# Norm and routing stage: query/key weight splitting moved to GpSimd and spread over two more unrolled units, tail reordered, and the wait for the shared-expert stores moved into the attention stage

A Trainium2 kernel in raw Bass, reviewed for correctness before it was run.

## The reference

~~~python
import numpy as np
import jax
import jax.numpy as jnp
def _softmax(x, axis=-1):
    return jax.nn.softmax(x, axis=axis)
def _gelu(x):
    return jax.nn.gelu(x, approximate=True)
def _silu(x):
    return jax.nn.silu(x)
def _sigmoid(x):
    return jax.nn.sigmoid(x)
def _layernorm(x, axis=-1, eps=1e-05):
    m = jnp.mean(x, axis=axis, keepdims=True)
    v = jnp.var(x, axis=axis, keepdims=True)
    return (x - m) / jnp.sqrt(v + eps)
def _scatter_add(tgt, idx, src, axis=0):
    return tgt.at[idx].add(src)
def _segment_sum(src, seg, n):
    return jax.ops.segment_sum(src, seg, n)
kernel_name = 'mk_prb_d1_jaxref_r4_6aeeba'
def setup_inputs(seed: int=0):
    np.random.seed(seed)
    _w = jnp.asarray
    def _L0_attn_setup():
        import jax, jax.numpy as jnp
        import numpy as np
        D_MODEL, D_K, D_V, H = (256, 64, 64, 16)
        B, N = (2, 512)
        key = jax.random.key(seed)
        ks = jax.random.split(key, 5)
        y = jax.random.normal(ks[0], (B, N, D_MODEL), dtype=jnp.float32)
        Wq = 0.001 * jax.random.normal(ks[1], (H * D_K, D_MODEL), dtype=jnp.float32)
        Wk = 0.001 * jax.random.normal(ks[2], (H * D_K, D_MODEL), dtype=jnp.float32)
        Wv = 0.001 * jax.random.normal(ks[3], (H * D_V, D_MODEL), dtype=jnp.float32)
        Wo = 0.001 * jax.random.normal(ks[4], (D_MODEL, H * D_V), dtype=jnp.float32)
        bq = jnp.zeros((H * D_K,), jnp.float32)
        bk = jnp.zeros((H * D_K,), jnp.float32)
        bv = jnp.zeros((H * D_V,), jnp.float32)
        bo = jnp.zeros((D_MODEL,), jnp.float32)
        return {'y': y, 'Wq': Wq, 'bq': bq, 'Wk': Wk, 'bk': bk, 'Wv': Wv, 'bv': bv, 'Wo': Wo, 'bo': bo}
    _L0_attn_in = _L0_attn_setup()
    def _L0_ffn_setup():
        import jax, jax.numpy as jnp
        import numpy as np
        B, S, D = (1, 512, 256)
        E, K, F = (64, 8, 192)
        SF = 192
        C = 128
        ROUTED_SCALE = 1.0
        def _moe_forward(x, router_w, w_gate, w_up, w_down, ws_gate_up, ws_down):
            T = x.shape[0]
            logits = x.astype(jnp.float32) @ router_w.T
            probs = jax.nn.softmax(logits, axis=-1)
            topk_w, topk_ids = jax.lax.top_k(probs, K)
            topk_w = topk_w / jnp.sum(topk_w, axis=-1, keepdims=True)
            topk_w = topk_w.astype(x.dtype)
            N = T * K
            flat_e = topk_ids.reshape(-1)
            flat_w = topk_w.reshape(-1)
            tok = jnp.arange(N) // K
            onehot = flat_e[:, None] == jnp.arange(E)[None, :]
            pos = jnp.cumsum(onehot, axis=0)[jnp.arange(N), flat_e] - 1
            valid = pos < C
            idx = jnp.where(valid, flat_e * C + pos, E * C)
            x_buf = jnp.zeros((E * C + 1, x.shape[1]), x.dtype).at[idx].set(x[tok])
            xb = x_buf[:E * C].reshape(E, C, -1)
            g = jnp.einsum('ecd,edf->ecf', xb, w_gate)
            u = jnp.einsum('ecd,edf->ecf', xb, w_up)
            h = jax.nn.silu(g) * u
            y = jnp.einsum('ecf,efd->ecd', h, w_down).reshape(E * C, -1)
            safe = jnp.where(valid, idx, 0)
            contrib = y[safe] * (flat_w * valid.astype(flat_w.dtype))[:, None]
            routed = jax.ops.segment_sum(contrib, tok, num_segments=T)
            routed = routed * ROUTED_SCALE
            gu = x @ ws_gate_up
            sg, su = (gu[:, :SF], gu[:, SF:])
            shared = jax.nn.silu(sg) * su @ ws_down
            return routed + shared
        key = jax.random.key(seed)
        ks = jax.random.split(key, 7)
        w = 0.02
        return {'hidden_states': jax.random.normal(ks[0], (B, S, D), jnp.float32), 'router_w': jax.random.normal(ks[1], (E, D), jnp.float32) * w, 'w_gate': jax.random.normal(ks[2], (E, D, F), jnp.float32) * w, 'w_up': jax.random.normal(ks[3], (E, D, F), jnp.float32) * w, 'w_down': jax.random.normal(ks[4], (E, F, D), jnp.float32) * w, 'ws_gate_up': jax.random.normal(ks[5], (D, 2 * SF), jnp.float32) * w, 'ws_down': jax.random.normal(ks[6], (SF, D), jnp.float32) * w}
    _L0_ffn_in = _L0_ffn_setup()
    _d = {'L0_attn_y': _L0_attn_in['y'], 'L0_attn_Wq': _L0_attn_in['Wq'], 'L0_attn_bq': _L0_attn_in['bq'], 'L0_attn_Wk': _L0_attn_in['Wk'], 'L0_attn_bk': _L0_attn_in['bk'], 'L0_attn_Wv': _L0_attn_in['Wv'], 'L0_attn_bv': _L0_attn_in['bv'], 'L0_attn_Wo': _L0_attn_in['Wo'], 'L0_attn_bo': _L0_attn_in['bo'], 'L0_ffn_router_w': _L0_ffn_in['router_w'], 'L0_ffn_w_gate': _L0_ffn_in['w_gate'], 'L0_ffn_w_up': _L0_ffn_in['w_up'], 'L0_ffn_w_down': _L0_ffn_in['w_down'], 'L0_ffn_ws_gate_up': _L0_ffn_in['ws_gate_up'], 'L0_ffn_ws_down': _L0_ffn_in['ws_down']}
    _x0 = _d['L0_attn_y']
    _d['L0_attn_y'] = jax.random.normal(jax.random.fold_in(jax.random.key(seed), 1), (8, 1024, 256), dtype=_x0.dtype)
    del _x0
    return _d
def reference(L0_attn_y, L0_attn_Wq, L0_attn_bq, L0_attn_Wk, L0_attn_bk, L0_attn_Wv, L0_attn_bv, L0_attn_Wo, L0_attn_bo, L0_ffn_router_w, L0_ffn_w_gate, L0_ffn_w_up, L0_ffn_w_down, L0_ffn_ws_gate_up, L0_ffn_ws_down):
    def _L0_attn_ref(y, Wq, bq, Wk, bk, Wv, bv, Wo, bo):
        import jax, jax.numpy as jnp
        import numpy as np
        D_MODEL, D_K, D_V, H = (256, 64, 64, 16)
        B, N = (2, 512)
        b_s, n, _ = y.shape
        scale = 1.0 / np.sqrt(D_K).astype(np.float32)
        q = (jnp.einsum('bnd,ed->bne', y, Wq) + bq).reshape(b_s, n, H, D_K).transpose(0, 2, 1, 3)
        k = (jnp.einsum('bnd,ed->bne', y, Wk) + bk).reshape(b_s, n, H, D_K).transpose(0, 2, 1, 3)
        v = (jnp.einsum('bnd,ed->bne', y, Wv) + bv).reshape(b_s, n, H, D_V).transpose(0, 2, 1, 3)
        att = jnp.einsum('bhqd,bhkd->bhqk', q, k) * scale
        att = jax.nn.softmax(att, axis=-1)
        out = jnp.einsum('bhqk,bhkd->bhqd', att, v)
        out = out.transpose(0, 2, 1, 3).reshape(b_s, n, H * D_V)
        out = jnp.einsum('bne,de->bnd', out, Wo) + bo
        return out
    def _L0_ffn_ref(hidden_states, router_w, w_gate, w_up, w_down, ws_gate_up, ws_down):
        import jax, jax.numpy as jnp
        import numpy as np
        B, S, D = (1, 512, 256)
        E, K, F = (64, 8, 192)
        SF = 192
        C = 128
        ROUTED_SCALE = 1.0
        def _moe_forward(x, router_w, w_gate, w_up, w_down, ws_gate_up, ws_down):
            T = x.shape[0]
            logits = x.astype(jnp.float32) @ router_w.T
            probs = jax.nn.softmax(logits, axis=-1)
            topk_w, topk_ids = jax.lax.top_k(probs, K)
            topk_w = topk_w / jnp.sum(topk_w, axis=-1, keepdims=True)
            topk_w = topk_w.astype(x.dtype)
            N = T * K
            flat_e = topk_ids.reshape(-1)
            flat_w = topk_w.reshape(-1)
            tok = jnp.arange(N) // K
            onehot = flat_e[:, None] == jnp.arange(E)[None, :]
            pos = jnp.cumsum(onehot, axis=0)[jnp.arange(N), flat_e] - 1
            valid = pos < C
            idx = jnp.where(valid, flat_e * C + pos, E * C)
            x_buf = jnp.zeros((E * C + 1, x.shape[1]), x.dtype).at[idx].set(x[tok])
            xb = x_buf[:E * C].reshape(E, C, -1)
            g = jnp.einsum('ecd,edf->ecf', xb, w_gate)
            u = jnp.einsum('ecd,edf->ecf', xb, w_up)
            h = jax.nn.silu(g) * u
            y = jnp.einsum('ecf,efd->ecd', h, w_down).reshape(E * C, -1)
            safe = jnp.where(valid, idx, 0)
            contrib = y[safe] * (flat_w * valid.astype(flat_w.dtype))[:, None]
            routed = jax.ops.segment_sum(contrib, tok, num_segments=T)
            routed = routed * ROUTED_SCALE
            gu = x @ ws_gate_up
            sg, su = (gu[:, :SF], gu[:, SF:])
            shared = jax.nn.silu(sg) * su @ ws_down
            return routed + shared
        b, s, d = hidden_states.shape
        x = hidden_states.reshape(-1, d)
        out = _moe_forward(x, router_w, w_gate, w_up, w_down, ws_gate_up, ws_down)
        return out.reshape(b, s, d)
    x = L0_attn_y
    xn = _layernorm(x, axis=-1)
    x = x + _L0_attn_ref(xn, L0_attn_Wq, L0_attn_bq, L0_attn_Wk, L0_attn_bk, L0_attn_Wv, L0_attn_bv, L0_attn_Wo, L0_attn_bo) + _L0_ffn_ref(xn, L0_ffn_router_w, L0_ffn_w_gate, L0_ffn_w_up, L0_ffn_w_down, L0_ffn_ws_gate_up, L0_ffn_ws_down)
    return x
_drawn_inputs = setup_inputs
def setup_inputs(seed=0):
    import zlib
    import numpy as np
    out = dict(_drawn_inputs(seed))
    spreads = {'L0_attn_bq': (0.0, 2.0),
     'L0_attn_bk': (0.0, 2.0),
     'L0_attn_bv': (0.0, 0.8),
     'L0_attn_bo': (0.0, 0.1)}
    factors = {'L0_attn_Wq': 200.0,
     'L0_attn_Wk': 64.0,
     'L0_attn_Wv': 64.0,
     'L0_attn_Wo': 8.0,
     'L0_ffn_router_w': 8.0,
     'L0_ffn_w_gate': 8.0,
     'L0_ffn_w_up': 8.0,
     'L0_ffn_w_down': 8.0,
     'L0_ffn_ws_gate_up': 3.865,
     'L0_ffn_ws_down': 3.873}
    for name, (base, spread) in spreads.items():
        noise = np.random.default_rng([zlib.crc32(name.encode()), seed]).standard_normal(out[name].shape)
        drawn = base * np.exp(spread * noise) if base else spread * noise
        out[name] = jnp.asarray(drawn.astype(out[name].dtype))
    for name, factor in factors.items():
        out[name] = (out[name] * factor).astype(out[name].dtype)
    return out
~~~

## The kernel before

This version passed the check below.

Parts that the change does not touch are left out, as marked.

~~~python
from contextlib import ExitStack
import concourse.bass as bass
from concourse import mybir
F32 = mybir.dt.float32
F32R = mybir.dt.float32r
BF16 = mybir.dt.bfloat16
U32 = mybir.dt.uint32
ALU = mybir.AluOpType
ACT = mybir.ActivationFunctionType
AX = mybir.AxisListType.X
P = 128
B, N, D = 8, 1024, 256
T = B * N
H, DK = 16, 64
HD = H * DK
PAIRS = H // 2
NP = B * PAIRS
E, TOPK, F, C = 64, 8, 192, 128
F2 = F - P
KD = D // P
TILES = T // P
KT = N // P
ROW = D + E
EPS = 1e-5
SCALE = float(DK) ** -0.5
HALF = 512
UNIT = 4
UNITS = TILES // UNIT
HIGH, LOW = 0, 1
DMA = 16
def alone(engine, met, *waits):
    waits = [(sem, v if isinstance(v, int) else engine.to_reg(v)) for sem, v in waits]
    engine.wait_ge(*met)
    for sem, value in waits:
# ... lines 35 to 39 left out
def norm_stage(nc, ctx, io, keep):
    def sb(name, shape, dt=F32):
        return ctx.enter_context(nc.sbuf_tensor(name, shape, dt))
    def sem(name):
        return ctx.enter_context(nc.semaphore(name))
# ... lines 45 to 92 left out
    wv_in = sem("wv_in")
    w_high = sem("w_high")
    w_low = sem("w_low")
    w_stored = sem("w_stored")
    ws_high = sem("ws_high")
    ws_low = sem("ws_low")
# ... lines 99 to 117 left out
    silu_ready = sem("silu_ready")
    hidden_ready = (sem("hidden0_ready"), sem("hidden1_ready"))
    hid_high = sem("hid_high")
    hid_low = sem("hid_low")
    down_filled = sem("down_filled")
    shared_ready = sem("shared_ready")
    v_filled = sem("v_filled")
    v_copied = sem("v_copied")
    normed_stored = sem("normed_stored")
    xt_stored = sem("xt_stored")
    weight_stored = sem("weight_stored")
    v_stored = sem("v_stored")
    shared_stored = sem("shared_stored")
    pads_stored = sem("pads_stored")
    rest_zero = sem("rest_zero")
    consts = sem("t_consts")
    x_v = io["x"].rearrange("(u t p) d -> u p t d", p=P, t=UNIT)
    rows_v = io["rows"][0:T, :].rearrange("(u t p) d -> u p t d", p=P, t=UNIT)
    moe_v = io["moe"][0:T, :].rearrange("(u t p) d -> u p t d", p=P, t=UNIT)
    block = ctx.enter_context(nc.Block())
    @block.sync
    def _(sp):
        def load_weights(n):
            if n:
                sp.wait_ge(w_low, n)
            sp.dma_start(wv32[:], io[("wv", "wq", "wk")[n]].rearrange("(k p) e -> p k e", p=P)).then_inc(wv_in, DMA)
        def store_weights(n):
            sp.wait_ge(w_high, n + 1)
            sp.wait_ge(w_low, n + 1)
            for part in range(2):
                for k in range(KD):
                    sp.dma_start(io["wqk"][:, :, n - 1, part, k, :].rearrange("h p c -> p h c"),
                                 f32(wqk[:, part, k, :]).rearrange("p (h c) -> p h c", c=P)
                                 ).then_inc(w_stored, DMA)
        sp.dma_start(x_in[:, 0], x_v[0]).then_inc(x_loaded, DMA)
        sp.dma_start(router[:], io["router"].rearrange("(k p) e -> p k e", p=P)).then_inc(weights_in, DMA)
        sp.dma_start(ws_gu32[:], io["ws_gu"].rearrange("(k p) e -> p k e", p=P)).then_inc(weights_in, DMA)
        sp.dma_start(ws_d0[:], io["ws_d"][0:P, :]).then_inc(weights_in, DMA)
        for half in (slice(0, F2), slice(F2, P)):
            sp.dma_start(ws_d1[half, :], io["ws_d"][P:F, :]).then_inc(weights_in, DMA)
        load_weights(0)
        sp.wait_ge(x_loaded, DMA)
        sp.dma_start(x_in[:, 1], x_v[1]).then_inc(x_loaded, DMA)
        def unit(i, par, ahead):
# ... lines 162 to 167 left out
            def after(sem, per_unit, *wait):
                if known(u, 1):
                    sp.wait_ge(*wait)
                else:
                    alone(sp, (x_loaded, DMA), (sem, DMA * per_unit * u), wait)
            after(normed_stored, 1, normed_ready, u + 1)
            sp.dma_start(rows_v[one, :, :, 0:D].rearrange("o p t d -> (o p) t d"), normed[:, par]
                         ).then_inc(normed_stored, DMA)
            after(xt_stored, 4, xt_lows, u + 1)
            for part, tile in ((HIGH, xt_high), (LOW, xt_low)):
                for k in range(KD):
                    sp.dma_start(io["xt"][bass.ds(i, 1), :, part, k, par * HALF:(par + 1) * HALF]
                                 .rearrange("o p c -> (o p) c"), f32(tile[:, par, k, :])).then_inc(xt_stored, DMA)
            after(weight_stored, 1, weight_ready, u + 1)
            sp.dma_start(rows_v[one, :, :, D:ROW].rearrange("o p t d -> (o p) t d"), weight[:, par]
                         ).then_inc(weight_stored, DMA)
            for t in range(UNIT):
                if t == 1 and not known(u, 1):
                    store_shared(i - 1 if par == 0 else i, 1 - par)
                if t == 0:
                    after(v_stored, UNIT, v_copied, (u * UNIT + t) * 2 + 2)
                else:
                    sp.wait_ge(v_copied, (u * UNIT + t) * 2 + 2)
                sp.dma_start(io["v"][bass.ds(i * PAIRS, PAIRS), :, par * UNIT + t, :].rearrange("h p c -> p h c"),
                             values[:, par, t, :].rearrange("p (h c) -> p h c", c=P)).then_inc(v_stored, DMA)
        def store_shared(i, par):
            u = i * 2 + par
            if known(u, 1):
                sp.wait_ge(shared_ready, 2 * u + 2)
            else:
                alone(sp, (x_loaded, DMA), (shared_stored, DMA * u), (shared_ready, 2 * u + 2))
            sp.dma_start(moe_v[bass.ds(u, 1)].rearrange("o p t d -> (o p) t d"), shared[:, par]).then_inc(shared_stored, DMA)
        load_weights(1)
        unit(0, 0, True)
        store_weights(1)
        load_weights(2)
        sp.wait_ge(zeros_set, 1)
        sp.dma_start(io["rows"][T:T + C, :], zeros[:]).then_inc(pads_stored, DMA)
        sp.dma_start(io["moe"][T:T + C, :], zeros[:, 0:D]).then_inc(pads_stored, DMA)
        unit(0, 1, True)
        store_weights(2)
        with sp.Fori(1, UNITS // 2 - 1) as i:
            unit(i, 0, True)
            unit(i, 1, True)
        unit(UNITS // 2 - 1, 0, False)
        sp.wait_ge(w_stored, DMA * 8)
        load_tokens(sp, io, keep, 0, 0)
        load_tokens(sp, io, keep, 0, 1)
        load_weights_of(sp, io, keep, 0, 0)
        load_weights_of(sp, io, keep, 1, 1)
        unit(UNITS // 2 - 1, 1, False)
        store_shared(UNITS // 2 - 1, 1)
        sp.wait_ge(pads_stored, DMA * 2)
        sp.wait_ge(normed_stored, DMA * UNITS)
        sp.wait_ge(xt_stored, DMA * 4 * UNITS)
        sp.wait_ge(weight_stored, DMA * UNITS)
        sp.wait_ge(v_stored, DMA * UNIT * UNITS)
        sp.wait_ge(shared_stored, DMA * UNITS)
    @block.gpsimd
    def _(pool):
        nc.gpsimd.memset(zeros[:], 0.0).then_inc(zeros_set, 1)
        nc.gpsimd.memset(minus_half[:], -0.5).then_inc(ready, 1)
        nc.gpsimd.memset(ident[:], 0.0).then_inc(ready, 1)
        pool.wait_ge(ready, 2)
        nc.gpsimd.affine_select(out=ident[:], in_=ident[:], compare_op=ALU.not_equal, fill=1.0, base=0,
                                pattern=[[-1, P]], channel_multiplier=1).then_inc(ready, 1)
        def power(v):
            pool.wait_ge(var_ready, v + 1)
            nc.gpsimd.tensor_tensor(rstd0[:], var_out[:], minus_half[:], ALU.pow).then_inc(pow_ready, 1)
        def low_part(v, par):
            pool.wait_ge(xt_highs, v + 1)
            if not known(v, 2):
                pool.wait_ge(xt_stored, DMA * 4 * (v - 1))
            for k in range(KD):
                last = nc.gpsimd.tensor_tensor(xt_low[:, par, k, :], xt32[:, par, k, :], f32(xt_high[:, par, k, :]),
                                               ALU.subtract)
            last.then_inc(xt_lows, 1)
        def unit(i, par, more):
            u = i * 2 + par
            if more:
                power(u + 1)
            pool.wait_ge(chosen_ready, u + 1)
            nc.gpsimd.tensor_copy(masks[:, bass.ds(u * UNIT, UNIT), :], chosen[:]).then_inc(mask_kept, 1)
            if more:
                low_part(u + 1, 1 - par)
            pool.wait_ge(silu_ready, u + 1)
            nc.gpsimd.tensor_tensor(hidden1[:], up_rest[:], silu[0:F2, 1, :], ALU.mult).then_inc(hidden_ready[1], 1)
            pool.wait_ge(hid_high, 2 * u + 1)
            nc.gpsimd.tensor_tensor(hid0[:, LOW], hidden0[:], f32(hid0[:, HIGH]), ALU.subtract).then_inc(hid_low, 1)
            pool.wait_ge(hid_high, 2 * u + 2)
            nc.gpsimd.tensor_tensor(hid1[0:F2, :], hidden1[:], f32(hid1[0:F2, :]), ALU.subtract).then_inc(hid_low, 1)
        def table_constants():
            nc.gpsimd.memset(upto[:], 1.0).then_inc(consts, 1)
            nc.gpsimd.memset(steps[:], 0.0).then_inc(consts, 1)
            pool.wait_ge(consts, 2)
            nc.gpsimd.affine_select(out=upto[:], in_=upto[:], compare_op=ALU.is_ge, fill=0.0, base=0,
                                    pattern=[[1, P]], channel_multiplier=-1).then_inc(consts, 1)
            nc.gpsimd.memset(steps[:, 0, TILES:P], 1.0).then_inc(consts, 1)
            nc.gpsimd.memset(steps[:, 1, TILES:TILES + 1], 1.0).then_inc(consts, 1)
            nc.gpsimd.iota(reach[:], pattern=[[1, P]], base=0, channel_multiplier=0,
                           allow_small_or_imprecise_dtypes=True).then_inc(consts, 1)
            nc.gpsimd.iota(slot_f[:], pattern=[[1, 1]], base=0, channel_multiplier=1,
                           allow_small_or_imprecise_dtypes=True).then_inc(consts, 1)
            nc.gpsimd.iota(pad_row[:], pattern=[[1, 1]], base=T, channel_multiplier=1,
                           allow_small_or_imprecise_dtypes=True).then_inc(consts, 1)
            nc.gpsimd.iota(expert_i[:], pattern=[[1, E]], base=0, channel_multiplier=0,
                           allow_small_or_imprecise_dtypes=True).then_inc(consts, 1)
        power(0)
        low_part(0, 0)
        unit(0, 0, True)
        unit(0, 1, True)
        table_constants()
        with pool.Fori(1, UNITS // 2 - 1) as i:
            unit(i, 0, True)
            unit(i, 1, True)
        unit(UNITS // 2 - 1, 0, True)
        unit(UNITS // 2 - 1, 1, False)
    @block.scalar
    def _(act):
        def weight_high(n):
            act.wait_ge(wv_in, DMA * (n + 1))
            if n == 2:
                act.wait_ge(w_stored, DMA * 4)
            nc.scalar.copy((wv if n == 0 else wqk)[:, HIGH], wv32[:]).then_inc(w_high, 1)
        def shared_high():
            act.wait_ge(weights_in, DMA * 5)
            nc.scalar.copy(ws_gu[:, HIGH], ws_gu32[:]).then_inc(ws_high, 1)
            nc.scalar.copy(wd0[:, HIGH], ws_d0[:])
            nc.scalar.copy(wd1[:, HIGH], ws_d1[:]).then_inc(ws_high, 1)
        def copy_xt(v, par):
            act.wait_ge(xt_filled, v + 1)
# ... lines 299 to 306 left out
        def unit(i, par, more, weights=None):
# ... lines 308 to 315 left out
            def one_plus_exp(c, rows):
                bank = down_ps if c else gate_ps
                act.wait_ge(gu_filled, 2 * u + c + 1)
                if not known(u, 1):
# ... lines 320 to 327 left out
            values_out(0, 2)
            if not known(u, 1):
                shared_out(u - 1, 1 - par)
            one_plus_exp(1, F2)
            values_out(2, 5)
            if more:
                copy_xt(u + 1, 1 - par)
            values_out(5, 8)
            act.wait_ge(hidden_ready[0], u + 1)
            if not known(u, 1):
                act.wait_ge(down_filled, 2 * u)
            nc.scalar.copy(hid0[:, HIGH], hidden0[:]).then_inc(hid_high, 1)
            if weights:
                weight_high(weights)
            if more:
                router_exp(u + 1)
            act.wait_ge(hidden_ready[1], u + 1)
            nc.scalar.copy(hid1[F2:P, :], hidden1[:])
            nc.scalar.copy(hid1[0:F2, :], hidden1[:]).then_inc(hid_high, 1)
        def shared_out(v, par):
            if not known(v, 2):
                act.wait_ge(shared_stored, DMA * (v - 1))
            for n in range(2):
                act.wait_ge(down_filled, 2 * v + n + 1)
                nc.scalar.copy(shared[:, par, 2 * n:2 * n + 2, :],
                               psum[:, n, :].rearrange("p (t d) -> p t d", d=D)).then_inc(shared_ready, 1)
        copy_xt(0, 0)
        shared_high()
        weight_high(0)
        router_exp(0)
        unit(0, 0, True, 1)
        unit(0, 1, True, 2)
        with act.Fori(1, UNITS // 2 - 1) as i:
            unit(i, 0, True)
            unit(i, 1, True)
        unit(UNITS // 2 - 1, 0, True)
        unit(UNITS // 2 - 1, 1, False)
        shared_out(UNITS - 1, 1)
    @block.vector
    def _(dve):
        NORM_LINKS, VEC = 7, 19
        def weight_low(n):
            part = wv if n == 0 else wqk
            dve.wait_ge(w_high, n + 1)
            nc.vector.tensor_tensor(part[:, LOW], wv32[:], f32(part[:, HIGH]), ALU.subtract).then_inc(w_low, 1)
        def linked(start, count):
            def link(ins, standing=False):
                count[0] += 1
                ins.then_inc(vec, 1)
                if standing:
                    alone(dve, (x_loaded, DMA), (vec, start + count[0]))
                else:
                    dve.wait_ge(vec, start + count[0])
            return link
        def variance(v, par, link):
            dve.wait_ge(x_loaded, DMA * (v + 1))
            for t in range(UNIT):
# ... lines 385 to 388 left out
            link(last)
            link(nc.vector.tensor_scalar(var_eps[:], meanvar[:, :, 1], EPS, None, ALU.add))
            nc.vector.tensor_copy(var_out[:], var_eps[:]).then_inc(var_ready, 1)
        def norm(v, par, link):
# ... lines 393 to 401 left out
            for t in range(UNIT):
                last = nc.vector.tensor_scalar(normed[:, par, t, :], x_in[:, par, t, :], meanvar[:, t, 0:1],
                                               rstd[:, t:t + 1], ALU.subtract, ALU.mult)
            last.then_inc(normed_ready, 1)
        def unit(i, par, more):
            u = i * 2 + par
            first = isinstance(u, int) and u < 2
            count = [0]
            link = linked(u * VEC + NORM_LINKS, count)
            if more:
                variance(u + 1, 1 - par, link)
            dve.wait_ge(router_filled, u + 1)
# ... lines 414 to 416 left out
            nc.vector.tensor_tensor(logit[:], scores, row4[:].rearrange("p (t o) -> p t o", o=1).to_broadcast(wide),
                                    ALU.subtract).then_inc(logits_ready, 1)
            dve.wait_ge(exp_ready, u + 1)
            link(nc.vector.tensor_reduce(out=row4[:], in_=prob_e[:], axis=AX, op=ALU.add))
# ... lines 421 to 439 left out
            nc.vector.tensor_tensor(weight[:, par], prob[:], row4[:].rearrange("p (t o) -> p t o", o=1)
                                    .to_broadcast(wide), ALU.mult).then_inc(weight_ready, 1)
            if more:
                norm(u + 1, 1 - par, link)
            for c, (rows, gate) in enumerate(((P, gate_ps), (F2, down_ps))):
                dve.wait_ge(exp_g_ready, 2 * u + c + 1)
                link(nc.vector.reciprocal(silu[0:rows, c, :], exp_g[0:rows, c, :]))
                if c:
                    nc.vector.tensor_tensor(silu[0:F2, 1, :], gate[0:F2, :], silu[0:F2, 1, :], ALU.mult
                                            ).then_inc(silu_ready, 1)
                else:
                    link(nc.vector.tensor_tensor(silu[:, 0, :], gate, silu[:, 0, :], ALU.mult))
                    if not known(u, 1):
                        dve.wait_ge(hid_low, 2 * u)
                    nc.vector.tensor_tensor(hidden0[:], up_ps, silu[:, 0, :], ALU.mult).then_inc(hidden_ready[0], 1)
            assert count[0] == VEC or not more, count[0]
        nc.vector.memset(f32(wd1[0:F2, LOW, :]), 0.0).then_inc(rest_zero, 1)
        first_links = linked(0, [0])
        variance(0, 0, first_links)
        norm(0, 0, first_links)
        dve.wait_ge(ws_high, 1)
        nc.vector.tensor_tensor(ws_gu[:, LOW], ws_gu32[:], f32(ws_gu[:, HIGH]), ALU.subtract).then_inc(ws_low, 1)
        weight_low(0)
        dve.wait_ge(ws_high, 2)
        nc.vector.tensor_tensor(wd0[:, LOW], ws_d0[:], f32(wd0[:, HIGH]), ALU.subtract)
        nc.vector.tensor_tensor(wd1[F2:P, LOW], ws_d1[F2:P], f32(wd1[F2:P, HIGH]), ALU.subtract).then_inc(ws_low, 1)
        unit(0, 0, True)
        weight_low(1)
        unit(0, 1, True)
        weight_low(2)
        with dve.Fori(1, UNITS // 2 - 1) as i:
            unit(i, 0, True)
            unit(i, 1, True)
        unit(UNITS // 2 - 1, 0, True)
        unit(UNITS // 2 - 1, 1, False)
    @block.tensor
    def _(pe):
        def transposes(u, par):
            pe.wait_ge(normed_ready, u + 1)
            if not known(u, 1):
                pe.wait_ge(xt_highs, u)
            if not known(u, 2):
# ... lines 482 to 487 left out
        def values_in(u, par, lo, hi):
            for n in range(lo, hi):
                t, half = n // 2, n % 2
                if not (isinstance(u, int) and u == 0 and n < 2):
                    pe.wait_ge(v_copied, 8 * u + n - 1)
                terms = [(xt_high, HIGH), (xt_high, LOW), (xt_low, HIGH)]
                for j, (tile, part) in enumerate(terms):
                    for k in range(KD):
                        last = nc.tensor.matmul(psum[:, 6 + n % 2, :], tile[:, par, k, t * P:(t + 1) * P],
                                                wv[:, part, k, half * HALF:(half + 1) * HALF],
                                                start=(j == 0 and k == 0), stop=(j == 2 and k == KD - 1))
                last.then_inc(v_filled, 1)
        def gate_up(u, par, c):
            if not known(u, 1):
                pe.wait_ge(hidden_ready[c], u)
            for out, col in ((down_ps, 2 * P),) if c else ((gate_ps, 0), (up_ps, P)):
                for j, (part, tile) in enumerate(((HIGH, xt_high), (LOW, xt_high), (HIGH, xt_low))):
                    for k in range(KD):
                        last = nc.tensor.matmul(out, ws_gu[:, part, k, col:col + P], tile[:, par, k, :],
                                                start=(j == 0 and k == 0), stop=(j == 2 and k == KD - 1))
            last.then_inc(gu_filled, 1)
        def route(u, par):
# ... lines 510 to 516 left out
            last.then_inc(router_filled, 1)
        def unit(i, par, more):
            u = i * 2 + par
            pe.wait_ge(xt_lows, u + 1)
            gate_up(u, par, 0)
            values_in(u, par, 0, 2)
            if not known(u, 1):
                down(u - 1)
            gate_up(u, par, 1)
            values_in(u, par, 2, 5)
            if more:
                transposes(u + 1, 1 - par)
            values_in(u, par, 5, 8)
            if more:
                route(u + 1, 1 - par)
        def down(v):
            pe.wait_ge(hid_high, 2 * v + 2)
            pe.wait_ge(hid_low, 2 * v + 2)
# ... lines 535 to 537 left out
            for n in range(2):
                for t in range(2):
                    cols = slice((2 * n + t) * P, (2 * n + t + 1) * P)
                    terms = ((hid0[:, HIGH, cols], wd0[:, HIGH]), (hid0[:, HIGH, cols], wd0[:, LOW]),
                             (hid0[:, LOW, cols], wd0[:, HIGH]), (hid1[:, cols], wd1[:, HIGH]),
                             (hid1[:, cols], wd1[:, LOW]))
                    for j, (tile, weights) in enumerate(terms):
                        last = nc.tensor.matmul(psum[:, n, t * D:(t + 1) * D], tile, weights,
                                                start=(j == 0), stop=(j == len(terms) - 1))
                last.then_inc(down_filled, 1)
        pe.wait_ge(ready, 3)
        transposes(0, 0)
        pe.wait_ge(weights_in, DMA * 5)
        route(0, 0)
        pe.wait_ge(ws_low, 1)
        pe.wait_ge(w_high, 1)
        pe.wait_ge(w_low, 1)
        unit(0, 0, True)
        unit(0, 1, True)
        with pe.Fori(1, UNITS // 2 - 1) as i:
            unit(i, 0, True)
            unit(i, 1, True)
        unit(UNITS // 2 - 1, 0, True)
        unit(UNITS // 2 - 1, 1, False)
        down(UNITS - 1)
        pe.wait_ge(consts, 9)
        pe.wait_ge(logits_ready, UNITS)
        pe.wait_ge(mask_kept, UNITS)
        for j in range(TILES):
            for n in range(2):
                nc.tensor.matmul(psum[n * TILES:(n + 1) * TILES, 2, 0:E], steps[:, n, TILES - j:2 * TILES - j],
                                 masks[:, j, :], start=(j == 0), stop=(j == TILES - 1))
SLOTS = 4
GROUP = KT // 2
RING = 3
SCORES = 4 * KT
SHUFFLES = 12
QUADS = 4 * SLOTS
ITEMS = ({2: "PJ", 4: "XT"}, {2: "PJ", 4: "GU"}, {2: "PJ"}, {2: "PJ", 4: "DN"})
HAS_ITEM = {"PJ": 3, "XT": 1, "GU": 1, "DN": 1}
FILLERS = (((), (), ("RECIP0", "RECIP1")),
           (("RECIP2", "RECIP3"), ("RAW1",), ("TOKEN0", "TOKEN1", "TOKEN2")),
           (("NORM0", "SILU0"), ("SILU1", "SILU2"), ("NORM1",)),
           ((), ("RAW0",), ()))
FULL = (True, True, True, True)
SECOND = (2, 3, 1, 0)
HEAD = [(0, (False, True, True, True)), (1, FULL), (2, FULL)]
LOOP0, LOOP1 = 3, NP - 3
TAIL = [(NP - 3, FULL), (NP - 2, (True, True, True, False)), (NP - 1, (True, True, False, False)),
        (NP, (True, False, False, False))]
assert (LOOP1 - LOOP0) % 2 == 0
def run_steps(engine, step):
    for s, flags in HEAD:
        step(s, s % 2, flags)
    with engine.Fori(0, (LOOP1 - LOOP0) // 2) as i:
        for k in range(2):
            step(i * 2 + LOOP0 + k, (LOOP0 + k) % 2, FULL)
# ... lines 595 to 598 left out
def at_most(v, most):
    return min(v, most) if isinstance(v, int) else v
SUM_PLACE = 8
SPREAD = 8
BLOCK = 32
TURNS = P // BLOCK
WORK_TILES = tuple(8 * g + 4 for g in range(1, SLOTS))
RING_TILES = [m for m in range(SCORES) if m not in WORK_TILES]
USERS = RING_TILES[:SUM_PLACE] + ["sum"] + RING_TILES[SUM_PLACE:]
assert len(USERS) % RING == 0
def ring_before(s, place, fin):
    user = USERS[place - RING]
    if user == "sum":
        if fin:
            return "sum", s
        user = USERS[place - 2 * RING]
    return "score", SCORES * (s if place >= RING else s - 1) + user + 1
def one(ap, i, pattern, out):
    return ap[bass.ds(i, 1)].rearrange(f"o {pattern} -> {out}", p=P)
FIRST_RELOAD = LOOP0 + 3
# ... lines 619 to 631 left out
def attention_stage(nc, ctx, io, keep):
    def sb(name, shape, dt=F32):
        return ctx.enter_context(nc.sbuf_tensor(name, shape, dt))
    def sem(name):
        return ctx.enter_context(nc.semaphore(name))
# ... lines 637 to 729 left out
    def _(pe):
        def ring_free(s, place, fin):
            kind, count = ring_before(s, place, fin)
            if not known(count, 1):
                pe.wait_ge(*((probs_ready, at_most(count, SCORES * NP)) if kind == "score" else (sum_copied, count)))
        def score(s, par, fin, g, i, h):
            half, kt, j = g // 2, GROUP * (g % 2) + i, 8 * g + 2 * i + h
# ... lines 737 to 927 left out
    def _(act):
# ... lines 929 to 952 left out
        def head():
            act.wait_ge(has_ones, 1)
            for n, part in enumerate(halves):
                mine = slice(n * E // 2, (n + 1) * E // 2)
                nc.scalar.copy(running[part, :], psum[halves[0], 2, mine]).then_inc(running_ready, 1)
                nc.scalar.copy(has[part, 1, :], psum[halves[1], 2, mine]).then_inc(running_ready, 1)
            def first_high(s, g, bank):
                which, half = g % 2, g // 2
# ... lines 961 to 1001 left out
    def _(dve):
# ... lines 1003 to 1007 left out
        def reduce(s, q):
            for h in range(2):
                dve.wait_ge(quad_filled, QUADS * (s + 1) + 2 * q + h + 1)
                col = GROUP * h + q % GROUP
                nc.vector.tensor_reduce(out=merged[:, q // GROUP, col:col + 1],
                                        in_=work[:, 2 * h:2 * h + 2, :].rearrange("p b c -> p (b c)"),
                                        axis=AX, op=ALU.max, negate=True).then_inc(quad_reduced, 1)
        def low_part(s, par, g, bank=None):
            which, half = g % 2, g // 2
            if bank is None:
# ... lines 1018 to 1020 left out
            nc.vector.scalar_tensor_tensor(
                out=low[:, par, which, cols], in0=bank, scalar=bias[:, par, which:which + 1],
                in1=f32(high[:, par, which, cols]), op0=ALU.add, op1=ALU.subtract).then_inc(lows_ready, 1)
        def shift(p, half):
            dve.wait_ge(quad_reduced, QUADS * p + 2 * GROUP * (half + 1))
# ... lines 1026 to 1028 left out
        def filler(s, par, flags, name):
# ... lines 1030 to 1056 left out
            elif name.startswith("SILU") and att:
                n = int(name[-1])
                if n == 0:
                    dve.wait_ge(gate_ready, s + 1)
                    nc.vector.tensor_scalar(silu[:], silu[:], 1.0, None, ALU.add).then_inc(silu_vec, 1)
                    return
                dve.wait_ge(silu_vec, 3 * s + 1)
# ... lines 1064 to 1145 left out
    def _(pool):
# ... lines 1147 to 1150 left out
        def gather_counts(s):
            nc.gpsimd.tensor_copy(count_slot[:], keep["count_row"][:, bass.ds(s + 1, 1)]).then_inc(slot_copied, 1)
            alone(pool, (standing, 1), (slot_copied, s + 2))
            nc.gpsimd.indirect_dma_start(
                out=count_rows[:], out_offset=None, in_=io["counts"],
                in_offset=bass.IndirectOffsetOnAxis(ap=count_slot[:, 0:1], axis=0)).then_inc(counts_loaded, DMA)
        def head():
# ... lines 1158 to 1161 left out
        def step(s, par, flags):
            fin, att, nxt, prj = flags
            if nxt:
                pool.wait_ge(tokens_ready, s + 1)
                gather_counts(s)
            for half in range(2) if att else ():
                for kt in range(1, KT):
                    if (half, kt) == (1, GROUP - 1):
# ... lines 1170 to 1175 left out
                    pool.wait_ge(probs_ready, SCORES * s + 16 * half + 2 * kt + 2)
                    total = sums1[:] if half else sums0[:, par]
                    if kt == 1:
                        if not known(s + half, 2):
                            pool.wait_ge(sum_filled, s - 1 + half)
                        first = probs[:, 0, :, :]
                    else:
                        first = total
                        pool.wait_ge(sums_added, 14 * s + 7 * half + kt - 1)
                    nc.gpsimd.tensor_tensor(total[:, 0, :], first[:, 0, :], probs[:, kt, 0, :], ALU.add)
                    nc.gpsimd.tensor_tensor(total[:, 1, :], first[:, 1, :], probs[:, kt, 1, :], ALU.add
                                            ).then_inc(sums_added, 1)
                if half == 0 and nxt:
                    fetch(s, par)
            if nxt and not att:
                fetch(s, par)
            if att:
                waits = [(y_weighted, s + 1)]
                if not known(s, 1):
                    waits.append((scattered, DMA * s))
                alone(pool, (standing, 1), *waits)
                nc.gpsimd.indirect_dma_start(
                    out=io["moe"], out_offset=bass.IndirectOffsetOnAxis(ap=token[:, par:par + 1], axis=0),
                    in_=y_e[:, par, :], in_offset=None, compute_op=ALU.add).then_inc(scattered, DMA)
        def fetch(s, par):
            alone(pool, (standing, 1), (tokens_ready, s + 2))
            nc.gpsimd.indirect_dma_start(
                out=x_e[:, 1 - par, :], out_offset=None, in_=io["rows"],
                in_offset=bass.IndirectOffsetOnAxis(ap=token[:, 1 - par:2 - par], axis=0)
            ).then_inc(tokens_loaded, DMA)
        head()
# ... lines 1207 to 1209 left out
    def _(sp):
        def shift_out(p, par, half):
            if known(p, 1):
                sp.wait_ge(shift_ready[half], p + 1)
            else:
                alone(sp, (standing, 1), (shift_placed[half], DMA * TURNS * p), (shift_ready[half], p + 1))
            for b in range(TURNS):
# ... lines 1217 to 1230 left out
        def store(p, half):
            if known(p, 1):
                sp.wait_ge(out_normed, 2 * p + half + 1)
            else:
                alone(sp, (standing, 1), (out_stored[half], DMA * p), (out_normed, 2 * p + half + 1))
            sp.dma_start(one(io["ot"][:, :, half * HALF:(half + 1) * HALF], p, "p c", "(o p) c"), out_raw[:, half, :]
# ... lines 1237 to 1319 left out
def output_stage(nc, ctx, io, keep):
    def sb(name, shape, dt=F32):
        return ctx.enter_context(nc.sbuf_tensor(name, shape, dt))
    def sem(name):
        return ctx.enter_context(nc.semaphore(name))
# ... lines 1325 to 1359 left out
    BATCH = 4
# ... lines 1361 to 1369 left out
    def _(sp):
        def unit(i, par):
            u = i * 2 + par
            waits = [(ot_loaded[0], DMA * u), (ot_loaded[1], DMA * u), (xm_loaded, 2 * DMA * u)] if not known(u, 1) else []
            if not known(u, 2):
                waits += [(ot_low, 2 * (u - 1)), (rest_ready, u - 1)]
# ... lines 1376 to 1399 left out
    def _(act):
        act.wait_ge(loaded_w, DMA)
        nc.scalar.copy(wo[:, HIGH], wo32[:]).then_inc(wo_high, 1)
        def unit(i, par):
            u = i * 2 + par
            if not known(u, 2):
                act.wait_ge(y_filled, 2 * (u - 1))
            for n in range(2):
                act.wait_ge(ot_loaded[n], DMA * (u + 1))
                pairs = slice(n * BATCH, (n + 1) * BATCH)
                nc.scalar.copy(ot[:, par, HIGH, pairs], ot32[:, par, pairs]).then_inc(ot_high, 1)
            if known(u, 1):
                act.wait_ge(const_filled, 1)
# ... lines 1413 to 1430 left out
    def _(dve):
        dve.wait_ge(wo_high, 1)
        nc.vector.tensor_tensor(wo[:, LOW], wo32[:], f32(wo[:, HIGH]), ALU.subtract).then_inc(wo_low, 1)
        def add_rest(u, par):
            dve.wait_ge(rest_ready, u + 1)
# ... lines 1436 to 1448 left out
        def unit(i, par):
            u = i * 2 + par
            for n in range(2):
                pairs = slice(n * BATCH, (n + 1) * BATCH)
                dve.wait_ge(ot_high, 2 * u + n + 1)
                nc.vector.tensor_tensor(ot[:, par, LOW, pairs], ot32[:, par, pairs], f32(ot[:, par, HIGH, pairs]),
                                        ALU.subtract).then_inc(ot_low, 1)
            if known(u, 1):
                dve.wait_ge(loaded_b, 2 * DMA)
# ... lines 1458 to 1504 left out
def build(nc, io):
    def dram(name, shape):
        return nc.dram_tensor(name, shape, F32, kind="Internal").ap()
# ... lines 1508 to 1510 left out
    io["v"] = dram("v", [NP, P, KT, P])
    io["wqk"] = dram("wqk_parts", [PAIRS, P, 2, 2, KD, P])
    io["counts"] = dram("counts_rows", [TILES * E, P])
    io["ot"] = dram("ot", [NP, P, N])
    with ExitStack() as ctx:
        keep = {
            "psum": ctx.enter_context(nc.psum_tensor("psum", [P, 8, HALF], F32)),
            "ident": ctx.enter_context(nc.sbuf_tensor("ident", [P, P], F32)),
        }
        for name in ("rank", "valid", "first"):
            keep[name] = ctx.enter_context(nc.sbuf_tensor(name, [P, E], F32))
        keep["x_t"] = ctx.enter_context(nc.sbuf_tensor("x_t", [P, 2, KD, N], F32R))
        keep["w_qk"] = ctx.enter_context(nc.sbuf_tensor("w_qk", [P, 2, 2, 2, KD, P], F32R))
        keep["bias"] = ctx.enter_context(nc.sbuf_tensor("bias", [P, 2, 2], F32))
        keep["loaded_w"] = ctx.enter_context(nc.semaphore("loaded_w"))
        keep["x_loaded"] = tuple(ctx.enter_context(nc.semaphore(f"xt_loaded{n}")) for n in range(2))
        keep["w_loaded"] = ctx.enter_context(nc.semaphore("w_loaded"))
        keep["count_row"] = ctx.enter_context(nc.sbuf_tensor("count_row", [P, E], U32))
        with ExitStack() as mctx:
            def table(name, shape, dt=F32):
                keep[name] = mctx.enter_context(nc.sbuf_tensor(name, shape, dt))
            table("masks", [P, TILES, E], BF16)
            table("upto", [P, P], BF16)
            table("steps", [P, 2, P], BF16)
            table("reach", [P, P])
            table("slot_f", [P, 1])
            table("pad_row", [P, 1])
            table("expert_i", [P, E])
            with ExitStack() as sub:
                norm_stage(nc, sub, io, keep)
            table("running", [P, E // 2])
# ... lines 1542 to 1546 left out
            table("rows_sb", [P, TILES // 2, P])
        with ExitStack() as sub:
            attention_stage(nc, sub, io, keep)
        with ExitStack() as sub:
            output_stage(nc, sub, io, keep)
def kernel(**inputs):
    import numpy as np
    import concourse.bacc as bacc
    from concourse.bass_utils import run_bass_kernel_spmd
    a = {k.replace("L0_", ""): np.asarray(v) for k, v in inputs.items()}
    arrays = {
        "x": a["attn_y"].reshape(T, D),
        "wq": a["attn_Wq"].T, "wk": a["attn_Wk"].T, "wv": a["attn_Wv"].T, "wo": a["attn_Wo"].T,
        "bqk": np.stack([a["attn_bq"].reshape(PAIRS, P), a["attn_bk"].reshape(PAIRS, P)], axis=-1),
        "bv": a["attn_bv"].reshape(PAIRS, P).T, "bo": a["attn_bo"].reshape(1, D),
# ... lines 1562 to 1569 left out
    for name, v in arrays.items():
        v = np.ascontiguousarray(v)
        feed[f"in_{name}"] = v
        io[name] = nc.dram_tensor(f"in_{name}", v.shape, F32, kind="ExternalInput").ap()
    io["out"] = nc.dram_tensor("out_y", (T, D), F32, kind="ExternalOutput").ap()
# ... lines 1575 to 1578 left out
~~~

## The change

The change takes load off the start and the end of the first stage. The low parts of Wq and Wk are computed on GpSimd instead of VectorE. Their loads, splits and stores are spread over four peeled units, so that they no longer hold up the unit pipeline. At the tail, the expert-count matmuls run before the last shared-expert down projection. The wait for the last shared-expert store moves to the point where the first expert scatter adds into `moe`, on a semaphore that now outlives the stage, so attention can start earlier.

~~~diff
--- before.py
+++ after.py
@@ -126,9 +126,9 @@
     normed_stored = sem("normed_stored")
     xt_stored = sem("xt_stored")
     weight_stored = sem("weight_stored")
     v_stored = sem("v_stored")
-    shared_stored = sem("shared_stored")
+    shared_stored = keep["shared_stored"]
     pads_stored = sem("pads_stored")
     rest_zero = sem("rest_zero")
     consts = sem("t_consts")
     x_v = io["x"].rearrange("(u t p) d -> u p t d", p=P, t=UNIT)
@@ -198,16 +198,18 @@
                 alone(sp, (x_loaded, DMA), (shared_stored, DMA * u), (shared_ready, 2 * u + 2))
             sp.dma_start(moe_v[bass.ds(u, 1)].rearrange("o p t d -> (o p) t d"), shared[:, par]).then_inc(shared_stored, DMA)
         load_weights(1)
         unit(0, 0, True)
-        store_weights(1)
-        load_weights(2)
         sp.wait_ge(zeros_set, 1)
         sp.dma_start(io["rows"][T:T + C, :], zeros[:]).then_inc(pads_stored, DMA)
         sp.dma_start(io["moe"][T:T + C, :], zeros[:, 0:D]).then_inc(pads_stored, DMA)
         unit(0, 1, True)
+        store_weights(1)
+        load_weights(2)
+        unit(1, 0, True)
+        unit(1, 1, True)
         store_weights(2)
-        with sp.Fori(1, UNITS // 2 - 1) as i:
+        with sp.Fori(2, UNITS // 2 - 1) as i:
             unit(i, 0, True)
             unit(i, 1, True)
         unit(UNITS // 2 - 1, 0, False)
         sp.wait_ge(w_stored, DMA * 8)
@@ -221,9 +223,8 @@
         sp.wait_ge(normed_stored, DMA * UNITS)
         sp.wait_ge(xt_stored, DMA * 4 * UNITS)
         sp.wait_ge(weight_stored, DMA * UNITS)
         sp.wait_ge(v_stored, DMA * UNIT * UNITS)
-        sp.wait_ge(shared_stored, DMA * UNITS)
     @block.gpsimd
     def _(pool):
         nc.gpsimd.memset(zeros[:], 0.0).then_inc(zeros_set, 1)
         nc.gpsimd.memset(minus_half[:], -0.5).then_inc(ready, 1)
@@ -241,14 +242,23 @@
             for k in range(KD):
                 last = nc.gpsimd.tensor_tensor(xt_low[:, par, k, :], xt32[:, par, k, :], f32(xt_high[:, par, k, :]),
                                                ALU.subtract)
             last.then_inc(xt_lows, 1)
-        def unit(i, par, more):
+        def weight_low(n):
+            pool.wait_ge(w_high, n + 1)
+            if n == 2:
+                pool.wait_ge(w_stored, DMA * 4)
+            for k in range(KD):
+                last = nc.gpsimd.tensor_tensor(wqk[:, LOW, k], wv32[:, k], f32(wqk[:, HIGH, k]), ALU.subtract)
+            last.then_inc(w_low, 1)
+        def unit(i, par, more, weights=None):
             u = i * 2 + par
             if more:
                 power(u + 1)
             pool.wait_ge(chosen_ready, u + 1)
             nc.gpsimd.tensor_copy(masks[:, bass.ds(u * UNIT, UNIT), :], chosen[:]).then_inc(mask_kept, 1)
+            if weights:
+                weight_low(weights)
             if more:
                 low_part(u + 1, 1 - par)
             pool.wait_ge(silu_ready, u + 1)
             nc.gpsimd.tensor_tensor(hidden1[:], up_rest[:], silu[0:F2, 1, :], ALU.mult).then_inc(hidden_ready[1], 1)
@@ -274,11 +284,13 @@
                            allow_small_or_imprecise_dtypes=True).then_inc(consts, 1)
         power(0)
         low_part(0, 0)
         unit(0, 0, True)
-        unit(0, 1, True)
+        unit(0, 1, True, 1)
         table_constants()
-        with pool.Fori(1, UNITS // 2 - 1) as i:
+        unit(1, 0, True)
+        unit(1, 1, True, 2)
+        with pool.Fori(2, UNITS // 2 - 1) as i:
             unit(i, 0, True)
             unit(i, 1, True)
         unit(UNITS // 2 - 1, 0, True)
         unit(UNITS // 2 - 1, 1, False)
@@ -336,41 +348,42 @@
             act.wait_ge(hidden_ready[0], u + 1)
             if not known(u, 1):
                 act.wait_ge(down_filled, 2 * u)
             nc.scalar.copy(hid0[:, HIGH], hidden0[:]).then_inc(hid_high, 1)
-            if weights:
-                weight_high(weights)
             if more:
                 router_exp(u + 1)
             act.wait_ge(hidden_ready[1], u + 1)
             nc.scalar.copy(hid1[F2:P, :], hidden1[:])
             nc.scalar.copy(hid1[0:F2, :], hidden1[:]).then_inc(hid_high, 1)
+            if weights:
+                weight_high(weights)
         def shared_out(v, par):
             if not known(v, 2):
                 act.wait_ge(shared_stored, DMA * (v - 1))
             for n in range(2):
                 act.wait_ge(down_filled, 2 * v + n + 1)
                 nc.scalar.copy(shared[:, par, 2 * n:2 * n + 2, :],
                                psum[:, n, :].rearrange("p (t d) -> p t d", d=D)).then_inc(shared_ready, 1)
+        shared_high()
         copy_xt(0, 0)
-        shared_high()
         weight_high(0)
         router_exp(0)
         unit(0, 0, True, 1)
-        unit(0, 1, True, 2)
-        with act.Fori(1, UNITS // 2 - 1) as i:
+        unit(0, 1, True)
+        unit(1, 0, True, 2)
+        unit(1, 1, True)
+        with act.Fori(2, UNITS // 2 - 1) as i:
             unit(i, 0, True)
             unit(i, 1, True)
         unit(UNITS // 2 - 1, 0, True)
         unit(UNITS // 2 - 1, 1, False)
         shared_out(UNITS - 1, 1)
     @block.vector
     def _(dve):
         NORM_LINKS, VEC = 7, 19
-        def weight_low(n):
-            part = wv if n == 0 else wqk
-            dve.wait_ge(w_high, n + 1)
-            nc.vector.tensor_tensor(part[:, LOW], wv32[:], f32(part[:, HIGH]), ALU.subtract).then_inc(w_low, 1)
+        def value_low():
+            dve.wait_ge(w_high, 1)
+            nc.vector.tensor_tensor(wv[:, LOW], wv32[:], f32(wv[:, HIGH]), ALU.subtract).then_inc(w_low, 1)
         def linked(start, count):
             def link(ins, standing=False):
                 count[0] += 1
                 ins.then_inc(vec, 1)
@@ -458,16 +471,14 @@
         variance(0, 0, first_links)
         norm(0, 0, first_links)
         dve.wait_ge(ws_high, 1)
         nc.vector.tensor_tensor(ws_gu[:, LOW], ws_gu32[:], f32(ws_gu[:, HIGH]), ALU.subtract).then_inc(ws_low, 1)
-        weight_low(0)
         dve.wait_ge(ws_high, 2)
         nc.vector.tensor_tensor(wd0[:, LOW], ws_d0[:], f32(wd0[:, HIGH]), ALU.subtract)
         nc.vector.tensor_tensor(wd1[F2:P, LOW], ws_d1[F2:P], f32(wd1[F2:P, HIGH]), ALU.subtract).then_inc(ws_low, 1)
+        value_low()
         unit(0, 0, True)
-        weight_low(1)
         unit(0, 1, True)
-        weight_low(2)
         with dve.Fori(1, UNITS // 2 - 1) as i:
             unit(i, 0, True)
             unit(i, 1, True)
         unit(UNITS // 2 - 1, 0, True)
@@ -558,16 +569,16 @@
             unit(i, 0, True)
             unit(i, 1, True)
         unit(UNITS // 2 - 1, 0, True)
         unit(UNITS // 2 - 1, 1, False)
-        down(UNITS - 1)
         pe.wait_ge(consts, 9)
         pe.wait_ge(logits_ready, UNITS)
         pe.wait_ge(mask_kept, UNITS)
         for j in range(TILES):
             for n in range(2):
                 nc.tensor.matmul(psum[n * TILES:(n + 1) * TILES, 2, 0:E], steps[:, n, TILES - j:2 * TILES - j],
                                  masks[:, j, :], start=(j == 0), stop=(j == TILES - 1))
+        down(UNITS - 1)
 SLOTS = 4
 GROUP = KT // 2
 RING = 3
 SCORES = 4 * KT
@@ -1190,9 +1201,11 @@
             if nxt and not att:
                 fetch(s, par)
             if att:
                 waits = [(y_weighted, s + 1)]
-                if not known(s, 1):
+                if known(s, 1):
+                    pool.wait_ge(keep["shared_stored"], DMA * UNITS)
+                else:
                     waits.append((scattered, DMA * s))
                 alone(pool, (standing, 1), *waits)
                 nc.gpsimd.indirect_dma_start(
                     out=io["moe"], out_offset=bass.IndirectOffsetOnAxis(ap=token[:, par:par + 1], axis=0),
@@ -1523,8 +1536,9 @@
         keep["w_qk"] = ctx.enter_context(nc.sbuf_tensor("w_qk", [P, 2, 2, 2, KD, P], F32R))
         keep["bias"] = ctx.enter_context(nc.sbuf_tensor("bias", [P, 2, 2], F32))
         keep["loaded_w"] = ctx.enter_context(nc.semaphore("loaded_w"))
         keep["x_loaded"] = tuple(ctx.enter_context(nc.semaphore(f"xt_loaded{n}")) for n in range(2))
+        keep["shared_stored"] = ctx.enter_context(nc.semaphore("shared_stored"))
         keep["w_loaded"] = ctx.enter_context(nc.semaphore("w_loaded"))
         keep["count_row"] = ctx.enter_context(nc.sbuf_tensor("count_row", [P, E], U32))
         with ExitStack() as mctx:
             def table(name, shape, dt=F32):
~~~

## The check

The check is the build for the chip, then a run in the instruction-level simulator with its race detector on. The run must end, and the outputs must be finite and agree with the reference within bounds. The ways it can end:

A. it passes
B. a data race: two accesses to the same memory (SBUF, PSUM or DRAM) that nothing orders, a PSUM bank conflict among them
C. a semaphore race: a wait that different increments can meet, or an increment or clear that is not ordered with a wait and can change what the wait sees
D. deadlock or hang: instructions wait on each other for ever, whether the build finds the cycle, the simulator stops, or the run times out
E. NaN or inf turns up in an output or on the way
F. wrong values: finite, but they differ from the reference by more than the check allows
G. a read of memory that was never written or still holds another tile's data, or an access out of bounds
H. the build refuses the kernel: no space, an operand or instruction that the hardware rules do not allow, or a check of the builder such as low-precision accumulation
I. the chip stops the program with an error

## The review, before the run

**Weight staging (`wv32`, `wqk`).** One staging buffer serves n = 0, 1, 2.
- `load_weights(1)` waits for `w_low` 1, which VectorE's `value_low` raises after waiting for `w_high` 1. `load_weights(2)` follows `store_weights(1)`, which waits for `w_high` 2 and `w_low` 2. Both readers of `wv32` are therefore done before each reload.
- ScalarE's second write to `wqk[:, HIGH]` waits for `w_stored` 64. Those four stores were issued after `w_low` 2, so GpSimd's read of the first high part is also done.
- GpSimd's second write to `wqk[:, LOW]` waits for `w_high` 3 and `w_stored` 64. Safe.
- `w_low` now has two incrementers. GpSimd's first increment needs `w_high` 2, hence `wv_in` 32, hence `load_weights(1)`, hence `w_low` 1. The order is fixed.
- `w_stored` totals 8 × 16 = 128, matching `sp.wait_ge(w_stored, DMA * 8)`.

**Deadlock.**
- ScalarE blocks at the end of u=2 on `wv_in` 48. SP reaches that load after unit u=1 and `w_low` 2, and GpSimd raises `w_low` 2 in the middle of u=1.
- GpSimd's `weight_low(2)` in u=3 needs ScalarE's u=2 only. SP's `store_weights(2)` comes after its u=3, and GpSimd's u=3 needs nothing SP issues later.
- The x tile for u=4 appears to be loaded in SP's u=2, though those lines are elided. No cycle found.
- SP, GpSimd and ScalarE peel units 0–3 and loop from 2. VectorE and PE loop from 1. All cover 16 units.

**Startup order.** `shared_high()` before `copy_xt(0, 0)` needs only `weights_in` 80. `value_low` after the shared low parts still precedes PE's `w_low` 1 wait. Safe.

**PE tail.** The count matmuls write bank 2. They wait for `logits_ready` 16, `mask_kept` 16 and `consts` 9, and `table_constants` makes exactly nine increments. `down(15)` writes banks 0 and 1. The layout lines are elided, but the `logits_ready` wait fits the router scores living in bank 2. Safe.

**DRAM `moe`.** Each shared store waits for the one before. The first scatter waits for `shared_stored` 16 × 16 = 256 under `known(s, 1)`, at s=0, which is in `HEAD` with `att` true. Later scatters follow in GpSimd order. The semaphore sits in the outer context, so its late increments are legal. Safe.

**SBUF `shared`: least trust.** `store_shared(UNITS // 2 - 1, 1)` issues a DMA that reads `shared[:, 1]`, 4 × 256 × 4 = 4096 bytes per partition. The deleted line `sp.wait_ge(shared_stored, DMA * UNITS)` was the only wait for that read to finish before the stage ended.

`shared` is allocated inside `norm_stage`, and `with ExitStack() as sub` frees it on return. The tables and attention buffers are then allocated over the same addresses. The stage's explicit closing waits suggest that the block's end does not cover DMAs in flight. By contrast, the DMAs that do cross the boundary, `load_tokens` and `load_weights_of`, target `x_t`, `w_qk` and `bias`, which live in the outer context. `shared` was not moved there; only its semaphore was.

After the change one instruction waits for 256: GpSimd, just before its first scatter, at the end of its step 0. By then PE, ScalarE, VectorE, GpSimd and DMAs have filled projections, probabilities, sums and expert rows with no dependence on that wait. Attention looks tight on space, since `mctx` closes and its tables share addresses with attention buffers. Those 4 KiB probably lie under something written early. The result is a write to SBUF unordered with a DMA read.

It is harmless if attention leaves that range alone, or first writes it after the scatter. The allocation lists are elided, so that cannot be closed.

**Numerics.** The split arithmetic is the same subtraction on another engine.

Chances: A 36%, B 53%, C 3%, D 3%, E 1%, F 1%, G 1%, H 1%, I 1%.

Forecast: B

## The result

The version read memory that it had not written, or went out of bounds.

~~~text
RuntimeError: Attempt to read data for sbuf tensor shared (id: 60) accessed memory that's potentially conflicting with
  - w_d1 (line 645, 
~~~

## The repair

A later version passed the same check. Against the failing version:

~~~diff
--- before.py
+++ after.py
@@ -121,19 +121,19 @@
     hid_low = sem("hid_low")
     down_filled = sem("down_filled")
     shared_ready = sem("shared_ready")
     v_filled = sem("v_filled")
     v_copied = sem("v_copied")
     normed_stored = sem("normed_stored")
     xt_stored = sem("xt_stored")
     weight_stored = sem("weight_stored")
     v_stored = sem("v_stored")
-    shared_stored = keep["shared_stored"]
+    shared_stored = sem("shared_stored")
     pads_stored = sem("pads_stored")
     rest_zero = sem("rest_zero")
     consts = sem("t_consts")
     x_v = io["x"].rearrange("(u t p) d -> u p t d", p=P, t=UNIT)
     rows_v = io["rows"][0:T, :].rearrange("(u t p) d -> u p t d", p=P, t=UNIT)
     moe_v = io["moe"][0:T, :].rearrange("(u t p) d -> u p t d", p=P, t=UNIT)
     block = ctx.enter_context(nc.Block())
     @block.sync
     def _(sp):
@@ -218,18 +218,19 @@
         load_weights_of(sp, io, keep, 0, 0)
         load_weights_of(sp, io, keep, 1, 1)
         unit(UNITS // 2 - 1, 1, False)
         store_shared(UNITS // 2 - 1, 1)
         sp.wait_ge(pads_stored, DMA * 2)
         sp.wait_ge(normed_stored, DMA * UNITS)
         sp.wait_ge(xt_stored, DMA * 4 * UNITS)
         sp.wait_ge(weight_stored, DMA * UNITS)
         sp.wait_ge(v_stored, DMA * UNIT * UNITS)
+        sp.wait_ge(shared_stored, DMA * UNITS)
     @block.gpsimd
     def _(pool):
         nc.gpsimd.memset(zeros[:], 0.0).then_inc(zeros_set, 1)
         nc.gpsimd.memset(minus_half[:], -0.5).then_inc(ready, 1)
         nc.gpsimd.memset(ident[:], 0.0).then_inc(ready, 1)
         pool.wait_ge(ready, 2)
         nc.gpsimd.affine_select(out=ident[:], in_=ident[:], compare_op=ALU.not_equal, fill=1.0, base=0,
                                 pattern=[[-1, P]], channel_multiplier=1).then_inc(ready, 1)
         def power(v):
@@ -1196,21 +1197,19 @@
                     nc.gpsimd.tensor_tensor(total[:, 0, :], first[:, 0, :], probs[:, kt, 0, :], ALU.add)
                     nc.gpsimd.tensor_tensor(total[:, 1, :], first[:, 1, :], probs[:, kt, 1, :], ALU.add
                                             ).then_inc(sums_added, 1)
                 if half == 0 and nxt:
                     fetch(s, par)
             if nxt and not att:
                 fetch(s, par)
             if att:
                 waits = [(y_weighted, s + 1)]
-                if known(s, 1):
-                    pool.wait_ge(keep["shared_stored"], DMA * UNITS)
-                else:
+                if not known(s, 1):
                     waits.append((scattered, DMA * s))
                 alone(pool, (standing, 1), *waits)
                 nc.gpsimd.indirect_dma_start(
                     out=io["moe"], out_offset=bass.IndirectOffsetOnAxis(ap=token[:, par:par + 1], axis=0),
                     in_=y_e[:, par, :], in_offset=None, compute_op=ALU.add).then_inc(scattered, DMA)
         def fetch(s, par):
             alone(pool, (standing, 1), (tokens_ready, s + 2))
             nc.gpsimd.indirect_dma_start(
                 out=x_e[:, 1 - par, :], out_offset=None, in_=io["rows"],
@@ -1531,19 +1530,18 @@
             "ident": ctx.enter_context(nc.sbuf_tensor("ident", [P, P], F32)),
         }
         for name in ("rank", "valid", "first"):
             keep[name] = ctx.enter_context(nc.sbuf_tensor(name, [P, E], F32))
         keep["x_t"] = ctx.enter_context(nc.sbuf_tensor("x_t", [P, 2, KD, N], F32R))
         keep["w_qk"] = ctx.enter_context(nc.sbuf_tensor("w_qk", [P, 2, 2, 2, KD, P], F32R))
         keep["bias"] = ctx.enter_context(nc.sbuf_tensor("bias", [P, 2, 2], F32))
         keep["loaded_w"] = ctx.enter_context(nc.semaphore("loaded_w"))
         keep["x_loaded"] = tuple(ctx.enter_context(nc.semaphore(f"xt_loaded{n}")) for n in range(2))
-        keep["shared_stored"] = ctx.enter_context(nc.semaphore("shared_stored"))
         keep["w_loaded"] = ctx.enter_context(nc.semaphore("w_loaded"))
         keep["count_row"] = ctx.enter_context(nc.sbuf_tensor("count_row", [P, E], U32))
         with ExitStack() as mctx:
             def table(name, shape, dt=F32):
                 keep[name] = mctx.enter_context(nc.sbuf_tensor(name, shape, dt))
             table("masks", [P, TILES, E], BF16)
             table("upto", [P, P], BF16)
             table("steps", [P, 2, P], BF16)
             table("reach", [P, P])
~~~

## Which parts matter

Each of these was run through the same check:

- only the part of the repair at lines 130 to 130 (from `shared_stored = keep["shared_stored"]`) of the failing version: was refused by the build ("AssertionError: semaphore name "shared_stored" already allocated /   line 1589, in kernel: build(nc, io) /   line 1554, in build: norm_stage(nc, sub, io, keep)")
- only the part of the repair at lines 227 to 227 (from `@block.gpsimd`) of the failing version: passed the check
- only the part of the repair at lines 1205 to 1207 (from `if known(s, 1):`) of the failing version: read memory that it had not written, or went out of bounds, as before

## Why

**The fault.** The change deleted `sp.wait_ge(shared_stored, DMA * UNITS)` from the end of the SP stream in `norm_stage`. That line was the only wait for the last shared-expert store to finish reading SBUF before the stage ended.

**The arithmetic.** `TILES` is 8192 / 128 = 64 and `UNITS` is 64 / 4 = 16. The last call, `store_shared(UNITS // 2 - 1, 1)`, has u = 7 × 2 + 1 = 15. Before it issues, it waits for `shared_stored` to reach 16 × 15 = 240, so the store of unit 14 has completed. Its own DMA reads `shared[:, par]` with `par` = 1, and its completion raises the semaphore from 240 to 256.

After the change SP still waits for `pads_stored`, `normed_stored`, `xt_stored`, `weight_stored` and `v_stored`. None of these counts that DMA. SP can therefore leave the block with the read still in flight.

**The reuse.** `shared` belongs to `norm_stage`, whose tensors are freed when its `with ExitStack() as sub` closes. `attention_stage` then allocates its own. The message names `w_d1 (line 645`. By the diff's offset of +11, line 645 of the failing version is `return ctx.enter_context(nc.sbuf_tensor(name, shape, dt))` inside `attention_stage`'s `sb`. So a DMA read of `shared` met bytes that attention had given to `w_d1`, and the simulator refused the read.

**Why the replacement wait does not help.** `pool.wait_ge(keep["shared_stored"], DMA * UNITS)` stands just before the first scatter at s = 0. It orders the store's write of `moe` before the scatter's add into `moe`. It does not hold back anything that attention does earlier, so it protects the destination in DRAM and leaves the source in SBUF unprotected.

**What the repair's parts show.**
- Restoring the SP wait alone passed. In that run the kept semaphore and the GpSimd wait were both still present.
- Removing the GpSimd wait alone failed as before.
- Making the semaphore local again, alone, was refused: the name was still allocated in `build`. Together with the removal of that outer allocation it is clean-up.

The restored line is a cure. SP cannot finish the stage until all sixteen stores have raised the count to 256, so the store has finished with `shared` before its bytes pass on.

The repair does not touch the split of Wq and Wk on GpSimd, the extra peeled units or the move of `down(UNITS - 1)` behind the count matmuls. These remain in the passing run of the SP wait alone, so they are not the fault.

**Not settled.** The message is cut off, so other conflicting tensors may have followed `w_d1`. The lines that allocate and fill `w_d1` are left out. Moving `shared` to the outer context, with the late wait kept, might also serve if space allows (not run).

## On a chip

It could do harm on a chip: if attention fills `w_d1` before the last store has read `shared[:, 1]`, bytes of `w_d1` go into the `moe` rows of unit 15, and nothing in the printed code would report it. The Trainium skill's page "DMA: Bandwidth & Descriptors" says that the completion semaphore is the ordering a kernel author has and that nothing orders DMAs across the 16 engines. Whether the overlap would occur in time on hardware was not run.

## The review in hindsight

The review found the cause and the place: "The deleted line `sp.wait_ge(shared_stored, DMA * UNITS)` was the only wait for that read to finish before the stage ended." The deciding step was to see that only the semaphore had moved to the outer context while the tensor `shared` had not.

It chose another letter. It concluded "The result is a write to SBUF unordered with a DMA read" and gave G 1%. That assumed the check would report two unordered accesses. The refused access was a read through `shared`, a tensor already released, over bytes given to a later one. Case G includes a read of memory that "still holds another tile's data", and `with ExitStack() as sub` shows that `shared` no longer exists once attention is built. That left G open beside B, so 1% was too low.

The remaining doubt, whether an attention tensor covers those bytes, depended on allocation lines that are left out.

## What to carry to other kernels

When a wait for an outgoing DMA moves to a later point, check both ends of that DMA. A wait before the next use of the destination does not protect the source buffer, whose bytes may be reused earlier. If a semaphore moves to an outer scope so that a DMA may cross a stage boundary, check whether the SBUF tensor that the DMA reads outlives the boundary too and, if it does not, what makes the reuse of its bytes wait for that DMA's full count. A read through a released tensor can be reported as a bad read rather than as a race.
